# A change to a kernel

A Trainium2 kernel in raw Bass. Each change is traced through the code before it is run; then its result is given, and at the end why.

## The inputs

The reference program's inputs, by name, type and shape:

~~~text
x: float32 [64, 128, 512]
ctx_2048: float32 [64, 128, 512]
mask_BxS2_bk0: bool [64, 128]
L0_ffn_G: float32 [512, 8]
L0_ffn_gate_w: float32 [8, 64, 512]
L0_ffn_up_w: float32 [8, 64, 512]
L0_ffn_down_w: float32 [8, 512, 64]
L0_ffn_lora_A: float32 [8, 16, 512]
L0_ffn_lora_B: float32 [8, 512, 16]
~~~

## The kernel

This version passes the check below. Parts that the changes do not touch are left out, as marked.

~~~python
from contextlib import ExitStack
import numpy as np
import concourse.bass as bass
from concourse import mybir
F32 = mybir.dt.float32
F32R = mybir.dt.float32r
BF16 = mybir.dt.bfloat16
I32 = mybir.dt.int32
U32 = mybir.dt.uint32
U8 = mybir.dt.uint8
ALU = mybir.AluOpType
ACT = mybir.ActivationFunctionType
AX = mybir.AxisListType
B, S, D = 64, 128, 512
P = 128
KD = D // P
E, FE, R = 8, 64, 16
TOK = B * S
EPS = 1e-5
BIG = 1e30
SCALE = 1.0 / np.sqrt(float(D))
TB = 4
NB = B // TB
EP = E - 1
REGION = TOK + 2 * P
PADS = [REGION * e + P for e in range(EP)]
FIRST = [at + P for at in PADS]
NOWHERE = EP * REGION
ROWS = NOWHERE + P
XW, SHIFT, RSTD, W1, ROW1, W2, ROW2, TOKEN = 520, 512, 513, 514, 515, 516, 517, 518
ZW = D + XW
NQ = TOK // P + EP - 1
GU = 2 * FE + R
WE = KD * GU
Q = FE // 2
KG = 3 * Q
assert 2 * R == Q
BA = 11
KA = TB * BA - (EP - 1)
COVER = TB * BA + 2 * EP
KEPT = 64
assert COVER <= NQ
GP = 32
# ... lines 44 to 49 left out
RX, RC, RE = 11, 6, 16
assert RC % 2 == 0
CG, CT = D, D + E
# ... lines 53 to 55 left out
IDENT, BEFORE, BASE, ROW0, LAST0, IOTA, NEXT, PART, SIGN, LOW, IDS, STRIPS = np.cumsum(
    [0, P, P, 2 * E, 2 * E, 2 * E, E, SEG, 1, 1, 1, TB]).tolist()
NCONST = STRIPS + 2 * E
def xattn_moe(nc, x, cc, mask, wg, dn, g, consts, out):
    with ExitStack() as stack:
        def sb_of(held, name, shape, dt=F32):
            return held.enter_context(nc.sbuf_tensor(name, [P] + shape, dt))
        def sb(name, shape, dt=F32):
            return sb_of(stack, name, shape, dt)
        def sem(name):
            return stack.enter_context(nc.semaphore(name))
        def bank(name):
            return stack.enter_context(nc.psum_tensor(name, [P, 512], F32))
        bank0, bank1, bank2, bank3 = (bank(f"bank{i}") for i in range(4))
# ... lines 70 to 76 stand in the diff
        dn_a, dn_b = sb("dn_a", [E, WE], F32R), sb("dn_b", [E, WE], F32R)
        wg_flat, a_flat, b_flat = (w[:].rearrange("p e f -> p (e f)") for w in (wg_sb, dn_a, dn_b))
        g_sb, g_mean, avg = sb("g_sb", [KD, E]), sb("g_mean", [E]), sb("avg", [P])
# ... lines 80 to 86 stand in the diff
        t1 = sb("t1", [2, KG])
        z_own = sb("z_own", [RO, ZW])
        hT = sb("hT", [2, KD, P])
        th, gg = sb("th", [2, FE]), sb("gg", [2, KG])
        ggT_a, ggT_b = sb("ggT_a", [2, P], F32R), sb("ggT_b", [2, P], F32R)
        Z = 16
        counts, filled, n_blocks = sb("counts", [2, E], I32), sb("filled", [2, E], I32), sb("n_blocks", [2, E], I32)
        left_i, total127, filled128 = sb("left_i", [2, E], I32), sb("total127", [2, E]), sb("filled128", [2, E])
        n_left, scan = sb("n_left", [2, E]), [sb(f"scan{i}", [2, Z + SEG]) for i in range(2)]
        starts, past, picked = sb("starts", [2, SEG + 1]), sb("past", [2, SEG]), sb("picked", [2, SEG])
        row_at, jump, jumps = sb("row_at", [2, SEG + 1]), sb("jump", [2, SEG]), sb("jumps", [2])
        bounds, over = sb("bounds", [2, SEG + 1]), sb("over", [2])
        lanes, skip = sb("lanes", [2, COVER - KA], BF16), sb("skip", [2, COVER - KA], I32)
        expert, table, table_i = sb("expert", [2]), sb("table", [4]), sb("table_i", [4, NQ], I32)
        with ExitStack() as sweep:
            dn_hi = sb_of(sweep, "dn_hi", [2, D])
            x_sb = sb_of(sweep, "x_sb", [RX, D])
            cc_sb = sb_of(sweep, "cc_sb", [RC, CW])
# ... lines 105 to 111 stand in the diff
            prob, rowsum, rinv = sb_of(sweep, "prob", [2, S]), sb_of(sweep, "rowsum", [2, 1]), sb_of(sweep, "rinv", [2, 1])
            pT = sb_of(sweep, "pT", [2, S])
# ... lines 114 to 123 stand in the diff
            slot = q % RI
            return z_own[:, slot, :] if slot < RO else z_shared[:, slot - RO, :]
        x1_rows = nc.dram_tensor("x1_rows", (ROWS, XW), F32).ap()
        z_rows = nc.dram_tensor("z_rows", (ROWS, ZW), F32).ap()
        x_loaded = [sem(f"x_loaded{i}") for i in range(RX)]
        cc_loaded = [sem(f"cc_loaded{i}") for i in range(RC)]
        const_loaded, g_loaded, wg_loaded, dn_loaded, dn_hi_ready, dn_low_left, dn_ready = map(
# ... lines 131 to 150 stand in the diff
        lanes_done, skip_ready = sem("lanes_done"), sem("skip_ready")
        padded = [sem(f"padded{k}") for k in range(2)]
        row_loaded = [sem(f"row_loaded{i}") for i in range(RI)]
        row_left = [sem(f"row_left{i}") for i in range(RI)]
        h_ready, hT_done, hT_ready, gu_done, th_ready, t1_ready, gg_ready, ggT_done, hi_ready, lo_ready, again, y_done, z_ready = map(
            sem, ("h_ready", "hT_done", "hT_ready", "gu_done", "th_ready", "t1_ready", "gg_ready", "ggT_done", "hi_ready", "lo_ready",
                  "again", "y_done", "z_ready"))
        def dn_part(i):
            return (dn_a, dn_b)[i % 2][:, i // 2, 0:D]
        def left(q, ring):
            return 16 * (q // ring)
# ... lines 162 to 171 stand in the diff
            return 0 <= t - stage < B
        def in_tick(t, stage):
# ... lines 174 to 176 left out
        def _(sp):
# ... lines 178 to 181 left out
            def load_cc(n):
                if n >= RC:
                    sp.wait_ge(readout_done, n - RC + 1)
                sp.dma_start(cc_sb[:, n % RC, :], cc[n]).then_inc(cc_loaded[n % RC], 16)
# ... lines 186 to 191 left out
            load_cc(1)
            load_x(5)
            load_cc(2)
            load_x(6)
            load_cc(3)
            load_x(7)
            load_x(8)
# ... lines 199 to 217 stand in the diff
                first = sp.value_load(table_i[KEPT:KEPT + 1, 2 + k, at:at + 1], min_val=0, max_val=ROWS - P)
                if q >= RI:
# ... lines 220 to 224 left out
            def scattered(batches):
                for i in range(RE // TB):
                    sp.wait_ge(x1_scattered[i], all_left(batches, i, RE // TB) * TB)
# ... lines 228 to 230 left out
            sp.wait_ge(tabT_ready, 1)
# ... lines 232 to 250 left out
        def _(pe):
            def turn_x(n):
# ... lines 253 to 255 left out
                for k in range(KD):
                    mm = pe.transpose(xT_ps[:, k * P:(k + 1) * P], xn[:, n % 2, k * P:(k + 1) * P], ident)
                mm.then_inc(xT_done, 1)
            def by_feature(n, k, width):
                at = CT + k * (S + E)
                return cc_sb[:, n % RC, at:at + width]
            def scores(n):
# ... lines 263 to 271 left out
                for k in range(KD):
                    mm = pe.matmul(sc_ps[:, 0:S + E], xnT[:, n % 2, k, :], by_feature(n, k, S + E), start=False, stop=(k == KD - 1))
                mm.then_inc(scores_done, 1)
            def strips_by_g(i):
# ... lines 276 to 281 left out
                for k in range(0, KD, 2):
                    for j in range(4):
                        mm = pe.matmul(rd_ps[0][j * GP:(j + 1) * GP, 0:S], g_strip[:, k + j % 2, :], by_feature(2 * i + j // 2, k + j % 2, S),
# ... lines 285 to 289 left out
            def mean_g():
                pe.wait_ge(avg_set, 1)
                pe.wait_ge(g_loaded, 16)
                for k in range(KD):
                    mm = pe.matmul(pT_ps[:, GMEAN:GMEAN + E], avg[:], g_sb[:, k, :], start=(k == 0), stop=(k == KD - 1))
                mm.then_inc(mean_done, 1)
            def turn_prob(n):
# ... lines 297 to 299 left out
                pe.transpose(pT_ps[:, 0:S], prob[:, n % 2, :], ident).then_inc(pT_done, 1)
            def readout(n):
                pe.wait_ge(pT_ready, n + 1)
                pe.wait_ge(prod_ready, n // 2 + 1)
                if n >= 2:
                    pe.wait_ge(logit_ready, n - 1)
# ... lines 306 to 339 stand in the diff
                    pe.matmul(rd_ps[1][:, 512:512 + P], ones[:], ones[:], start=True, stop=True)
            pe.wait_ge(ones_set, 1)
# ... lines 342 to 344 left out
            pe.matmul(rt_ps[:, 0:B], any_sb[0:B, :].broadcast_to([B, P]), ident[0:B, 0:B], start=True, stop=True).then_inc(valid_done, 1)
            warm_up(WARM[1])
            for t in range(SWEEP):
                if in_sweep(t, 1):
# ... lines 349 to 368 left out
            def turn_h(q):
# ... lines 370 to 375 left out
                for k in range(KD):
                    mm = pe.transpose(hT_ps[q % 2][:, k * P:(k + 1) * P], rows_of(q)[:, k * P:(k + 1) * P], ident)
                mm.then_inc(hT_done, 1)
            def expert_at(q):
                k, at = divmod(q, NQ)
# ... lines 381 to 385 left out
            def gate_up(q, at):
# ... lines 387 to 389 left out
                for k in range(KD):
                    mm = pe.matmul(gu_ps[q % 2][:, 0:GU], hT[:, q % 2, k, :], wg_flat[:, bass.ds(at + k * GU, GU)], start=(k == 0), stop=(k == KD - 1))
# ... lines 392 to 408 left out
            for t in range(TICKS):
                turn, into, gated, back = (in_tick(t, i) for i in range(4))
# ... lines 411 to 424 left out
                if back is not None:
                    down(back, experts.pop(back))
                if t == RANKED:
                    rank(NB - 1)
                if t == SHARED:
                    total(NB)
                if t == TABLE:
                    turn_table(1, KA, NQ)
# ... lines 433 to 439 stand in the diff
                act.wait_ge(xT_done, n + 1)
                if n >= 2:
# ... lines 442 to 448 left out
            def keep_part(n):
# ... lines 450 to 453 left out
                act.activation(xg[:, n % 2, :], sc_ps[:, S:S + E], ACT.Copy, scale=std1[:, m % 2, b:b + 1]).then_inc(part_ready, 1)
# ... lines 455 to 459 left out
            def keep_prod(i):
                slot = 2 * i % RC
                act.wait_ge(prod_done, i + 1)
# ... lines 463 to 469 stand in the diff
                               bias=norm[:, m % 2, 0, b, 0:1]).then_inc(xn_ready, 1)
            def down_hi(i):
                act.wait_ge(dn_loaded, 16 * (i + 1))
                if i >= 2:
                    act.wait_ge(dn_ready, i - 1)
                act.activation(dn_hi[:, i % 2, :].bitcast(F32R), dn_part(i).bitcast(F32), ACT.Copy, scale=const_sb[:, SIGN:SIGN + 1]).then_inc(dn_hi_ready, 1)
            def down_left(i):
                act.wait_ge(dn_hi_ready, i + 1)
                act.activation(dn_part(i).bitcast(F32), dn_part(i).bitcast(F32), ACT.Copy, scale=const_sb[:, LOW:LOW + 1]).then_inc(dn_low_left, 1)
# ... lines 479 to 498 left out
            act.copy(valid[:], rt_ps[:, 0:B]).then_inc(valid_ready, 1)
            act.wait_ge(valid_ready, 1)
            for t in range(SWEEP):
# ... lines 502 to 505 left out
                if in_sweep(t, 0):
                    keep_xT(t)
                if in_sweep(t, 1):
                    keep_part(t - 1)
                    softmax_exp(t - 1)
                if in_sweep(t, -1):
                    normalise_x(t + 1)
                if in_sweep(t, 1) and t % 2 == 1:
# ... lines 514 to 523 stand in the diff
                act.activation(row[:, 0:D], row[:, D:2 * D], ACT.Identity, scale=row[:, D + RSTD:D + RSTD + 1],
                               bias=row[:, D + SHIFT:D + SHIFT + 1]).then_inc(h_ready, 1)
# ... lines 526 to 542 left out
            for t in range(TICKS):
# ... lines 544 to 552 left out
                if t == SHARED - 1:
                    router_exp(NB - 1)
        @block.vector
        def _(dve):
            def stats_x(n):
                dve.wait_ge(x_loaded[n % RX], 16 * (n // RX + 1))
                if n >= 2:
                    dve.wait_ge(mv1_ready, n - 1)
# ... lines 561 to 570 stand in the diff
                dve.memset(bias[:], 0.0).then_inc(bias_ready, 1)
                dve.wait_ge(any_ready, 1)
                dve.wait_ge(bias_ready, 1)
                dve.tensor_scalar(bias[0:B, 0:S], mask_sb[0:B, :], any_sb[0:B, :], BIG, ALU.subtract, ALU.mult).then_inc(bias_ready, 1)
            def mask_scores(n):
# ... lines 576 to 578 left out
                dve.tensor_tensor_reduce(masked[:, n % 2, :], sc_ps[:, 0:S], zeros[:], -SCALE, 3e38, ALU.add, ALU.min,
# ... lines 580 to 585 left out
            def add_readout(n):
# ... lines 587 to 592 left out
                dve.scalar_tensor_tensor(out=xe[:, n % RE, 0:D], in0=rd_ps[n % 2][:, RD:RG], scalar=rinv[:, n % 2, :], in1=x_sb[:, n % RX, :],
                                         op0=ALU.mult, op1=ALU.add).then_inc(x1_ready, 1)
            def stats_x1(n):
                dve.wait_ge(x1_ready, n + 1)
                if n >= 2:
                    dve.wait_ge(mv2_ready, n - 1)
                dve.bn_stats(st2[:, n % 2, :], xe[:, n % RE, 0:D]).then_inc(st2_done, 1)
# ... lines 600 to 607 stand in the diff
                m, b = divmod(n, TB)
                dve.wait_ge(part_ready, n + 1)
# ... lines 610 to 613 left out
                dve.scalar_tensor_tensor(out=lg[:, m % 2, b, :], in0=rd_ps[n % 2][:, RG:RG + E], scalar=rinv[:, n % 2, :], in1=xg[:, n % 2, :],
                                         op0=ALU.mult, op1=ALU.add).then_inc(logit_ready, 1)
            def slots_of(m):
                at = TB * m % RE
                return slice(at, at + TB)
            def best(n):
                m, b = divmod(n, TB)
                dve.wait_ge(logit_ready, n + 1)
                if m >= 2 and b == 0:
                    dve.wait_ge(gap_step, 2 * (m - 1))
# ... lines 624 to 630 left out
            def choose_pair(m):
                first, second = which[:, m % 2, :, 0], which[:, m % 2, :, 1]
                dve.wait_ge(which_ready, TB * m + TB)
                if m >= 1:
                    dve.wait_ge(turn_step, 2 * m)
                    dve.wait_ge(hot_ready, m)
                dve.tensor_tensor(pair[:, :, 0], first, second, ALU.min)
                dve.tensor_tensor(pair[:, :, 1], first, second, ALU.max)
                dve.tensor_tensor(turned[:], first, second, ALU.is_gt).then_inc(pair_ready, 1)
# ... lines 640 to 647 stand in the diff
            def locate_place(m):
                counted = rt_ps[:, 0:TB * 2 * E]
                dve.wait_ge(count_done, m + 1)
# ... lines 651 to 657 stand in the diff
                with nc.allow_low_precision(reason="one row number and zeros, exact in float32"):
                    dve.tensor_reduce(xe[:, slots_of(m), ROW1:ROW2 + 1:2].bitcast(I32), place[:], AX.X, ALU.add).then_inc(row_ready, 1)
            def weigh_sum(m):
                dve.wait_ge(lexp_ready, m + 1)
                dve.tensor_reduce(lsum[:], lexp[:, :, 0:E], AX.X, ALU.add).then_inc(lsum_ready, 1)
            def weigh_inverse(m):
                dve.wait_ge(lsum_ready, m + 1)
                dve.reciprocal(linv[:], lsum[:]).then_inc(linv_ready, 1)
            def weigh_row(m):
                own = slots_of(m)
                dve.wait_ge(linv_ready, m + 1)
# ... lines 669 to 674 stand in the diff
                dve.wait_ge(mean_ready, 1)
                dve.tensor_tensor(g_strip[:, :, 0:E], g_sb[:], g_mean[:].rearrange("p (k e) -> p k e", k=1).broadcast_to([P, KD, E]), ALU.subtract).then_inc(g_centred, 1)
            EARLY, LATE = 4, 26
            q_here = const_sb[:, PART:PART + 1]
# ... lines 679 to 689 stand in the diff
                dve.tensor_scalar(scan[0][:, :, Z:Z + E], filled[:], 1.0, None, ALU.mult).then_inc(tab_step, 1)
# ... lines 691 to 697 stand in the diff
                dve.tensor_scalar(n_blocks[:], left_i[:], 7, None, ALU.logical_shift_right).then_inc(tab_step, 1)
                dve.wait_ge(tab_step, 19)
                dve.tensor_scalar(n_left[:], n_blocks[:], 1.0, None, ALU.mult).then_inc(tab_step, 1)
            def late_blocks():
                two, others = (scan[0][:, :, Z + i * E:Z + (i + 1) * E] for i in (1, 2))
                dve.tensor_scalar(scan[0][:, :, Z:Z + E], filled[:], 1.0, None, ALU.mult).then_inc(tab_step, 1)
                dve.wait_ge(tab_step, 20)
                dve.tensor_scalar(two, n_left[:], 2.0, None, ALU.min).then_inc(tab_step, 1)
                dve.scalar_tensor_tensor(out=starts[:, :, E:2 * E], in0=n_left[:], scalar=-float(P), in1=total127[:], op0=ALU.mult, op1=ALU.add).then_inc(tab_step, 1)
                dve.wait_ge(tab_step, 23)
                dve.tensor_tensor(others, n_left[:], two, ALU.subtract).then_inc(tab_step, 1)
                dve.tensor_tensor(starts[:, :, E:2 * E], starts[:, :, E:2 * E], per_pass(LAST0, E), ALU.add).then_inc(tab_step, 1)
                dve.wait_ge(tab_step, 25)
                dve.scalar_tensor_tensor(out=starts[:, :, 2 * E:SEG], in0=two, scalar=float(P), in1=starts[:, :, E:2 * E], op0=ALU.mult, op1=ALU.add).then_inc(tab_step, 1)
# ... lines 712 to 738 left out
            def overlap():
# ... lines 740 to 744 left out
                dve.tensor_tensor(jump[:], jump[:], past[:], ALU.mult).then_inc(tab_step, 1)
                dve.wait_ge(tab_step, 44)
                dve.tensor_reduce(over[:], jump[:], AX.X, ALU.add).then_inc(tab_step, 1)
            def overlap_lanes():
                dve.wait_ge(tab_step, 45)
                dve.wait_ge(table_ready, 4)
                dve.tensor_tensor(over[:], over[:], table[:, 2:4], ALU.subtract).then_inc(tab_step, 1)
                dve.wait_ge(tab_step, 46)
                dve.tensor_scalar(over[:], over[:], 0.0, float(P), ALU.max, ALU.min).then_inc(tab_step, 1)
                dve.wait_ge(tab_step, 47)
                for k in range(2):
                    dve.tensor_scalar(lanes[:, k, :], ident[:, KA:COVER], over[:, k:k + 1], None, ALU.mult).then_inc(tab_step, 1)
            def keep_skip():
                dve.wait_ge(lanes_done, 1)
                dve.tensor_scalar(skip[:].rearrange("p k q -> p (k q)"), rt_ps[:, OVER:OVER + 2 * (COVER - KA)], q_here, float(ROWS),
                                  ALU.is_gt, ALU.mult).then_inc(skip_ready, 1)
# ... lines 761 to 768 stand in the diff
            dve.memset(scan[1][:], 0.0).then_inc(tab_set, 1)
            dve.memset(starts[:], float(NOWHERE)).then_inc(tab_set, 1)
# ... lines 771 to 779 left out
            for t in range(SWEEP):
                if in_sweep(t, 1):
                    mask_scores(t - 1)
                if in_sweep(t, 2):
# ... lines 784 to 793 stand in the diff
                    choose_hot((t - 6) // TB)
                if in_sweep(t, 8) and (t - 8) % TB == 0:
                    locate_row((t - 8) // TB)
                if in_sweep(t, 9) and (t - 9) % TB == 0:
# ... lines 798 to 800 left out
                ahead = read_ahead(t)
# ... lines 802 to 809 left out
                for n in ahead[1:]:
                    stats_x(n)
                    mean_x(n)
                if t == 1:
                    dve.wait_ge(tab_set, 4)
                    dve.wait_ge(const_loaded, 16)
                    dve.tensor_copy(starts[:, :, 0:E], per_pass(ROW0, E)).then_inc(tab_set, 1)
# ... lines 817 to 822 stand in the diff
                if t == TALLY + 1:
                    filled_blocks()
# ... lines 825 to 862 left out
            def add_expert(q):
# ... lines 864 to 870 left out
                dve.scalar_tensor_tensor(out=row[:, D:2 * D], in0=y_ps[q % 2][:], scalar=row[:, weight:weight + 1], in1=row[:, D:2 * D],
                                         op0=ALU.mult, op1=ALU.add).then_inc(z_ready, 1)
            dve.memset(t1[:, :, Q:2 * Q], 2.0)
            for t in range(TICKS):
                into, part, back = (in_tick(t, i) for i in (1, 2, 3))
# ... lines 876 to 880 left out
                if back is not None:
                    add_expert(back)
                if t == RANKED + 1:
                    locate_place(NB - 1)
# ... lines 885 to 890 stand in the diff
                    late_counts()
                if t == SHARED + 2 * PACE:
# ... lines 893 to 901 left out
                if t == TABLE:
                    keep_table(1, KA, NQ)
# ... lines 904 to 906 left out
                    overlap_lanes()
                if t == SKIP:
# ... lines 909 to 962 stand in the diff
                pool.wait_ge(gap_step, 2 * m + 2)
                pool.wait_ge(pair_ready, m + 1)
                pool.tensor_tensor(lexp[:, :, E], lexp[:, :, 1], turned[:], ALU.mult).then_inc(turn_step, 1)
                pool.wait_ge(turn_step, 2 * m + 1)
                pool.tensor_tensor(lexp[:, :, E + 1], lexp[:, :, 1], lexp[:, :, E], ALU.subtract).then_inc(turn_step, 1)
# ... lines 968 to 974 stand in the diff
                                        bounds_check=ROWS - 1, oob_is_err=False).then_inc(x1_scattered[m % (RE // TB)], 16)
            def down_parts(i):
                pool.wait_ge(dn_low_left, i + 1)
                pool.tensor_tensor(dn_part(i), dn_part(i).bitcast(F32), dn_hi[:, i % 2, :], ALU.add).then_inc(dn_ready, 1)
# ... lines 979 to 987 left out
            pool.memset(ones[:], 1.0).then_inc(ones_set, 1)
            pool.memset(nhalf[:], -0.5).then_inc(set_up, 1)
            pool.memset(avg[:], 1.0 / D).then_inc(avg_set, 1)
            pool.memset(xe[:, :, TOKEN + 1:XW], 0.0)
            pool.memset(pad[:], 0.0).then_inc(pad_set, 1)
            pool.wait_ge(set_up, 1)
            for i in range(len(early)):
# ... lines 995 to 1000 stand in the diff
                    pool.wait_ge(x1_ready, min(t - 2, B))
# ... lines 1002 to 1019 stand in the diff
                    scatter_x1(B - TB + q // 3)
def kernel(x, ctx_2048, mask_BxS2_bk0, L0_ffn_G, L0_ffn_gate_w, L0_ffn_up_w, L0_ffn_down_w, L0_ffn_lora_A, L0_ffn_lora_B):
# ... lines 1022 to 1026 left out
    by_feature = ctx.transpose(0, 2, 1).reshape(B, KD, P, S).transpose(0, 2, 1, 3)
# ... lines 1028 to 1033 left out
    back = np.stack([np.concatenate([down[:Q], lora_b, lora_b, down[Q:], again], 0) for again in (down[:Q], down[Q:])], 1)
# ... lines 1035 to 1048 left out
    for j in range(4):
        at = STRIPS + j // 2 * E
# ... lines 1051 to 1058 left out
~~~

## The check

Each version is built for the chip and then run in the instruction-level simulator with its race detector on. The run must end, and the outputs must be finite and agree with the reference within bounds. A version can fail by a data race, a semaphore race, a deadlock, NaN or inf, wrong values, a read of memory that it has not written, or a refusal by the build. The simulator fills memory that was never written with NaN and refuses most reads of bytes that still belong to an earlier tile.

## Change 1, to the kernel above

~~~diff
--- before.py
+++ after.py
@@ -70,7 +70,7 @@
         rd_ps = [stack.enter_context(nc.psum_tensor(f"rd{i}", [P, 1024], F32)) for i in range(2)]
         RD, RG = 256, 768
         xT_ps, sc_ps, pT_ps, rt_ps = bank0, bank1, bank2, bank3
-        GMEAN, TOTAL, TABLES, OVER, PROD = 128, 64, 128, 320, 128
+        GMEAN, TABLES, OVER, PROD = 128, (64, 256), 448, 128
         hT_ps, gu_ps = (bank0, bank1), (bank2, rd_ps[0][:, 512:1024])
         gT_ps, y_ps = rd_ps[0][:, 0:512], (rd_ps[1][:, 0:512], rd_ps[1][:, 512:1024])
         wg_sb = sb("wg_sb", [E, WE])
@@ -80,7 +80,7 @@
         g_strip, g_parts = sb("g_strip", [KD, GP]), sb("g_parts", [S])
         const_sb = sb("const_sb", [NCONST])
         ident = const_sb[:, IDENT:IDENT + P]
-        before, ones, tile_of = sb("before", [P], BF16), sb("ones", [P], BF16), sb("tile_of", [B], BF16)
+        before, after, ones, tile_of = sb("before", [P], BF16), sb("after", [P], BF16), sb("ones", [P], BF16), sb("tile_of", [B], BF16)
         base = sb("base", [2 * E], BF16)
         nhalf = sb("nhalf", [2, TB])
         pad, zeros = sb("pad", [ZW]), sb("zeros", [S])
@@ -105,7 +105,7 @@
             mask_sb, any_sb = sb_of(sweep, "mask_sb", [S], U8), sb_of(sweep, "any_sb", [1])
             bias, valid = sb_of(sweep, "bias", [S + E], BF16), sb_of(sweep, "valid", [B])
             st1, mv, var = sb_of(sweep, "st1", [2, 6]), sb_of(sweep, "mv", [2, 2, TB, 2]), sb_of(sweep, "var", [2, TB])
-            neg, norm = sb_of(sweep, "neg", [2, TB]), sb_of(sweep, "norm", [2, 2, TB, 2])
+            neg, norm = sb_of(sweep, "neg", [2, TB]), sb_of(sweep, "norm", [2, 1, TB, 2])
             std1, xg, lg = sb_of(sweep, "std1", [2, TB]), sb_of(sweep, "xg", [2, E]), sb_of(sweep, "lg", [2, TB, E])
             xn, xnT = sb_of(sweep, "xn", [2, D]), sb_of(sweep, "xnT", [2, KD, P])
             masked, rowmin = sb_of(sweep, "masked", [2, S]), sb_of(sweep, "rowmin", [2, 1])
@@ -114,10 +114,9 @@
             xe = sb_of(sweep, "xe", [RE, XW])
             st2 = sb_of(sweep, "st2", [2, 6])
             top, which = sb_of(sweep, "top", [2, TB, E]), sb_of(sweep, "which", [2, TB, E], U32)
-            sums = sb_of(sweep, "sums", [3, 2 * E])
             lexp, lsum, linv = sb_of(sweep, "lexp", [TB, E + 2]), sb_of(sweep, "lsum", [TB]), sb_of(sweep, "linv", [TB])
             pair, turned = sb_of(sweep, "pair", [TB, 2]), sb_of(sweep, "turned", [TB])
-            hot = sb_of(sweep, "hot", [2, TB + 1, 2 * E], BF16)
+            hot = sb_of(sweep, "hot", [2, TB, 2 * E], BF16)
             place = sb_of(sweep, "place", [TB, 2, E])
         z_shared = sb("z_shared", [RS, ZW])
         def rows_of(q):
@@ -131,20 +130,21 @@
             sem, ("const_loaded", "g_loaded", "wg_loaded", "dn_loaded", "dn_hi_ready", "dn_low_left", "dn_ready"))
         mask_loaded = sem("mask_loaded")
         set_up, ones_set, pad_set, before_ready = sem("set_up"), sem("ones_set"), sem("pad_set"), sem("before_ready")
-        st1_done, mv1_ready, norm_step, xn_ready = map(sem, ("st1_done", "mv1_ready", "norm_step", "xn_ready"))
+        st1_done, mv1_ready, early_step, norm_step, xn_ready = map(sem, ("st1_done", "mv1_ready", "early_step", "norm_step", "xn_ready"))
+        x_var_ready, x_scale_ready, x_norm_ready = map(sem, ("x_var_ready", "x_scale_ready", "x_norm_ready"))
         xT_done, xnT_ready, scores_done = map(sem, ("xT_done", "xnT_ready", "scores_done"))
         any_ready, valid_done, valid_ready, bias_ready = map(sem, ("any_ready", "valid_done", "valid_ready", "bias_ready"))
         masked_ready, prob_ready, rinv_ready = map(sem, ("masked_ready", "prob_ready", "rinv_ready"))
         pT_done, pT_ready, readout_done, x1_ready = map(sem, ("pT_done", "pT_ready", "readout_done", "x1_ready"))
-        st2_done, mv2_ready, kept_norm = map(sem, ("st2_done", "mv2_ready", "kept_norm"))
+        st2_done, mv2_ready = map(sem, ("st2_done", "mv2_ready"))
         avg_set, mean_done, mean_ready, g_centred = map(sem, ("avg_set", "mean_done", "mean_ready", "g_centred"))
         strips_done, strips_ready, prod_done, prod_ready, part_ready, logit_ready = map(
             sem, ("strips_done", "strips_ready", "prod_done", "prod_ready", "part_ready", "logit_ready"))
-        seen_step = sem("seen_step")
+        after_set = sem("after_set")
         top_ready, which_ready, pair_ready, gap_step, turn_step, lexp_ready, hot_ready = map(
             sem, ("top_ready", "which_ready", "pair_ready", "gap_step", "turn_step", "lexp_ready", "hot_ready"))
-        lsum_ready, linv_ready, count_done, place_ready, row_ready, seen_ready, token_ready, weight_ready = map(
-            sem, ("lsum_ready", "linv_ready", "count_done", "place_ready", "row_ready", "seen_ready", "token_ready", "weight_ready"))
+        lsum_ready, linv_ready, count_done, place_ready, row_ready, token_ready, weight_ready = map(
+            sem, ("lsum_ready", "linv_ready", "count_done", "place_ready", "row_ready", "token_ready", "weight_ready"))
         x1_scattered = [sem(f"x1_scattered{i}") for i in range(RE // TB)]
         total_done, tab_set, tab_step, table_ready, tabT_done, tabT_ready = map(
             sem, ("total_done", "tab_set", "tab_step", "table_ready", "tabT_done", "tabT_ready"))
@@ -162,10 +162,8 @@
         def all_left(n, slot, ring):
             return 16 * len(range(slot, n, ring))
         early = [(0, 1), (1, 2), (2, TB), (TB, TB + 2), (TB + 2, 2 * TB)]
-        def norm_steps(m):
-            return 5 * len(early) + 5 * (m + 1) - max(0, m + 3 - NB)
-        def x_norm_steps(n):
-            return next((5 * (i + 1) for i, (lo, hi) in enumerate(early) if n < hi), norm_steps(n // TB - 2))
+        def early_group(n):
+            return next(i for i, (lo, hi) in enumerate(early) if n < hi)
         def read_ahead(t):
             return {0: [], 1: [4, 5], 2: [6, 7], 3: [8, 9]}.get(t, [t + 6] if t + 6 < B else [])
         def in_sweep(t, stage):
@@ -199,19 +197,21 @@
             load_cc(4)
             load_x(9)
             load_x(10)
+            load_cc(5)
             sp.wait_ge(pad_set, 2)
             for n in range(5, B):
+                if n + 1 < B:
+                    load_cc(n + 1)
                 if n + 6 < B:
                     load_x(n + 6)
-                load_cc(n)
-                if n % 4 == 0 and n // 4 - 2 in range(E):
-                    e = n // 4 - 2
+                if n % 6 == 1 and (n - 7) // 6 in range(E):
+                    e = (n - 7) // 6
                     sp.dma_start(wg_sb[:, e, :], wg[:, e, :]).then_inc(wg_loaded, 16)
-                if n % 4 == 2 and n // 4 - 2 in range(E):
-                    at = (PADS + [NOWHERE])[n // 4 - 2]
+                if n % 6 == 4 and (n - 10) // 6 in range(E):
+                    at = (PADS + [NOWHERE])[(n - 10) // 6]
                     sp.dma_start(x1_rows[at:at + P, :], pad[:, D:ZW]).then_inc(padded[0], 16)
-                if n % 2 == 1 and (n - 9) // 2 in range(2 * E):
-                    i = (n - 9) // 2
+                if n % 3 == 0 and (n - 6) // 3 in range(2 * E):
+                    i = (n - 6) // 3
                     sp.dma_start(dn_part(i).bitcast(F32), dn[:, i % 2, i // 2, :]).then_inc(dn_loaded, 16)
             def load_block(q):
                 k, at = divmod(q, NQ)
@@ -306,34 +306,38 @@
                     pe.wait_ge(x1_ready, n - 1)
                 pe.matmul(rd_ps[n % 2][:, RD:512], pT[:, n % 2, :], cc_sb[:, n % RC, 0:512 - RD], start=True, stop=True)
                 pe.matmul(rd_ps[n % 2][:, 512:RG + E], pT[:, n % 2, :], cc_sb[:, n % RC, 512 - RD:CT], start=True, stop=True).then_inc(readout_done, 1)
+            def add_rest(m):
+                pe.wait_ge(place_ready, m + 1)
+                if m == 0:
+                    pe.wait_ge(after_set, 1)
+                counted, chosen = rt_ps[:, 0:TB * 2 * E], hot[:, m % 2, :, :].rearrange("p b f -> p (b f)")
+                mm = pe.matmul(counted, after[:], chosen, start=False, stop=False, skip_group_check=True)
+                for ahead in range(1, TB):
+                    mm = pe.matmul(counted[:, 0:(TB - ahead) * 2 * E], ones[:], chosen[:, ahead * 2 * E:], start=False, stop=(ahead == TB - 1), skip_group_check=True)
+                return mm
             def rank(m):
-                i, width = m % 2, 2 * E
-                counted = rt_ps[:, 0:TB * width]
+                counted, chosen = rt_ps[:, 0:TB * 2 * E], hot[:, m % 2, :, :].rearrange("p b f -> p (b f)")
                 pe.wait_ge(hot_ready, m + 1)
-                pe.wait_ge(seen_ready, m + 1)
                 if m == 0:
                     pe.wait_ge(before_ready, 3)
-                if m >= 1:
-                    pe.wait_ge(place_ready, m)
-                if m == BA:
+                    pe.matmul(counted, ones[:], base[:].rearrange("p (b f) -> p b f", b=1).broadcast_to([P, TB, 2 * E]), start=True, stop=False, skip_group_check=True)
+                elif m == BA:
                     pe.wait_ge(tab_step, 1)
-                if m > BA:
-                    pe.wait_ge(tabT_ready, 1)
-                chosen = hot[:, i, 0:TB, :].rearrange("p b f -> p (b f)")
-                pe.matmul(counted, ones[:], base[:].rearrange("p (b f) -> p b f", b=1).broadcast_to([P, TB, width]), start=True, stop=False)
-                pe.matmul(counted, before[:], chosen, start=False, stop=False)
+                else:
+                    if m > BA:
+                        pe.wait_ge(tabT_ready, 1)
+                    add_rest(m - 1)
+                mm = pe.matmul(counted, before[:], chosen, start=False, stop=False, skip_group_check=True)
                 for back in range(1, TB):
-                    pe.matmul(counted[:, back * width:], ones[:], chosen[:, 0:(TB - back) * width], start=False, stop=False)
-                pe.matmul(counted, ones[:], hot[:, i, TB:TB + 1, :].broadcast_to([P, TB, width]), start=False, stop=True).then_inc(count_done, 1)
+                    mm = pe.matmul(counted[:, back * 2 * E:], ones[:], chosen[:, 0:(TB - back) * 2 * E], start=False, stop=(back == TB - 1), skip_group_check=True)
+                mm.then_inc(count_done, 1)
             def total(m):
-                pe.wait_ge(seen_ready, m + 1)
-                pe.wait_ge(place_ready, m)
-                pe.matmul(rt_ps[:, TOTAL:TOTAL + 2 * E], ones[:], hot[:, m % 2, TB, :], start=True, stop=True).then_inc(total_done, 1)
+                add_rest(m - 1).then_inc(total_done, 1)
             def turn_table(i, lo, hi):
                 pe.wait_ge(table_ready, 2 * i + 2)
                 for k in range(4):
-                    at = TABLES + k * (hi - lo)
-                    mm = pe.matmul(rt_ps[:, at:at + hi - lo], table[:, k:k + 1].broadcast_to([P, P]), ident[:, lo:hi], start=True, stop=True)
+                    at = TABLES[i] + k * (hi - lo)
+                    mm = pe.matmul(rt_ps[:, at:at + hi - lo], table[:, k:k + 1].broadcast_to([P, P]), ident[:, lo:hi], start=False, stop=True, skip_group_check=True)
                 mm.then_inc(tabT_done, 1)
             def warm_up(n):
                 for _ in range(n):
@@ -433,7 +437,7 @@
                 if t == SKIP:
                     pe.wait_ge(tab_step, 49)
                     pe.wait_ge(tabT_ready, 2)
-                    pe.matmul(rt_ps[:, OVER:OVER + 2 * (COVER - KA)], ones[:], lanes[:].rearrange("p k q -> p (k q)"), start=True, stop=True).then_inc(lanes_done, 1)
+                    pe.matmul(rt_ps[:, OVER:OVER + 2 * (COVER - KA)], ones[:], lanes[:].rearrange("p k q -> p (k q)"), start=False, stop=True, skip_group_check=True).then_inc(lanes_done, 1)
         @block.scalar
         def _(act):
             def keep_xT(n):
@@ -463,7 +467,10 @@
                 act.copy(cc_sb[:, slot:slot + 2, CG:CT], rd_ps[0][:, PROD:PROD + 2 * E].rearrange("p (n e) -> p n e", n=2)).then_inc(prod_ready, 1)
             def normalise_x(n):
                 m, b = divmod(n, TB)
-                act.wait_ge(norm_step, x_norm_steps(n))
+                if m < 2:
+                    act.wait_ge(early_step, 5 * early_group(n) + 5)
+                else:
+                    act.wait_ge(x_norm_ready, 2 * (m - 1))
                 if n >= 2:
                     act.wait_ge(xT_done, n - 1)
                 act.activation(xn[:, n % 2, :], x_sb[:, n % RX, :], ACT.Identity, scale=norm[:, m % 2, 0, b, 1:2],
@@ -514,10 +521,10 @@
                     keep_strips((t - 1) // 2)
                 if in_sweep(t, 8) and (t - 8) % TB == 0:
                     router_exp((t - 8) // TB)
-                if t % 2 == 1 and (t - 15) // 2 in range(2 * E):
-                    down_hi((t - 15) // 2)
-                if t % 2 == 0 and (t - 16) // 2 in range(2 * E):
-                    down_left((t - 16) // 2)
+                if t % 3 == 1 and (t - 10) // 3 in range(2 * E):
+                    down_hi((t - 10) // 3)
+                if t % 3 == 2 and (t - 11) // 3 in range(2 * E):
+                    down_left((t - 11) // 3)
             def normalise(q):
                 row = rows_of(q)
                 act.wait_ge(row_loaded[q % RI], 16 * (q // RI + 1))
@@ -561,10 +568,27 @@
                 dve.bn_stats(st1[:, n % 2, :], x_sb[:, n % RX, :]).then_inc(st1_done, 1)
             def mean_x(n):
                 m, b = divmod(n, TB)
-                if m >= 2:
-                    dve.wait_ge(norm_step, x_norm_steps(n - 2 * TB))
+                if m in (2, 3):
+                    dve.wait_ge(early_step, 5 * early_group(n - 2 * TB) + 5)
+                if m >= 4:
+                    dve.wait_ge(x_norm_ready, 2 * (m - 3))
                 dve.wait_ge(st1_done, n + 1)
                 dve.bn_aggr(mv[:, m % 2, 0, b, :], st1[:, n % 2, :]).then_inc(mv1_ready, 1)
+            def x_var(m):
+                dve.wait_ge(mv1_ready, TB * (m + 1))
+                if m >= 3:
+                    dve.wait_ge(x_scale_ready, m - 2)
+                    dve.wait_ge(x_norm_ready, 2 * (m - 2))
+                else:
+                    dve.wait_ge(early_step, 5 * len(early))
+                dve.tensor_scalar(var[:, 0, :], mv[:, m % 2, 0, :, 1], EPS, None, ALU.add).then_inc(x_var_ready, 1)
+            def x_norm(m):
+                dve.wait_ge(x_scale_ready, m - 1)
+                dve.wait_ge(x_var_ready, m - 1)
+                dve.wait_ge(part_ready, TB * (m - 1))
+                dve.scalar_tensor_tensor(out=norm[:, m % 2, 0, :, 0], in0=mv[:, m % 2, 0, :, 0], scalar=-1.0, in1=norm[:, m % 2, 0, :, 1],
+                                         op0=ALU.mult, op1=ALU.mult).then_inc(x_norm_ready, 1)
+                dve.tensor_tensor(std1[:, m % 2, :], var[:, 0, :], norm[:, m % 2, 0, :, 1], ALU.mult).then_inc(x_norm_ready, 1)
             def mask_rows():
                 dve.wait_ge(mask_loaded, 16)
                 dve.tensor_reduce(any_sb[0:B, :], mask_sb[0:B, :], AX.X, ALU.max).then_inc(any_ready, 1)
@@ -600,8 +624,7 @@
             def mean_x1(n):
                 m, b = divmod(n, TB)
                 if m >= 2:
-                    dve.wait_ge(norm_step, norm_steps(m - 2))
-                    dve.wait_ge(kept_norm, m - 1)
+                    dve.wait_ge(norm_step, 4 * (m - 1))
                 dve.wait_ge(st2_done, n + 1)
                 dve.bn_aggr(mv[:, m % 2, 1, b, :], st2[:, n % 2, :]).then_inc(mv2_ready, 1)
             def add_logits(n):
@@ -640,8 +663,8 @@
             def choose_hot(m):
                 dve.wait_ge(pair_ready, m + 1)
                 if m >= 2:
-                    dve.wait_ge(seen_ready, m)
-                dve.tensor_tensor(hot[:, m % 2, 0:TB, :].rearrange("p b (k e) -> p b k e", k=2),
+                    dve.wait_ge(count_done, m)
+                dve.tensor_tensor(hot[:, m % 2, :, :].rearrange("p b (k e) -> p b k e", k=2),
                                   pair[:].rearrange("p b (k o) -> p b k o", o=1).broadcast_to([P, TB, 2, E]),
                                   const_sb[:, IOTA:IOTA + E].rearrange("p (b k e) -> p b k e", b=1, k=1).broadcast_to([P, TB, 2, E]),
                                   ALU.is_equal).then_inc(hot_ready, 1)
@@ -651,7 +674,7 @@
                 dve.wait_ge(hot_ready, m + 1)
                 if m >= 1:
                     dve.wait_ge(row_ready, m)
-                dve.tensor_tensor(place[:].rearrange("p b k e -> p (b k e)"), counted, hot[:, m % 2, 0:TB, :].rearrange("p b f -> p (b f)"),
+                dve.tensor_tensor(place[:].rearrange("p b k e -> p (b k e)"), counted, hot[:, m % 2, :, :].rearrange("p b f -> p (b f)"),
                                   ALU.mult).then_inc(place_ready, 1)
             def locate_row(m):
                 dve.wait_ge(place_ready, m + 1)
@@ -669,6 +692,8 @@
                 dve.scalar_tensor_tensor(out=xe[:, own, W1:W2 + 1:2], in0=lexp[:, :, E:E + 2], scalar=0.5,
                                          in1=linv[:].rearrange("p (b o) -> p b o", o=1).broadcast_to([P, TB, 2]),
                                          op0=ALU.mult, op1=ALU.mult).then_inc(weight_ready, 1)
+            def number(m):
+                dve.tensor_scalar(xe[:, slots_of(m), TOKEN].bitcast(I32), const_sb[:, IDS:IDS + TB], float(TB * P * m), None, ALU.add).then_inc(token_ready, 1)
             def centre_g():
                 dve.wait_ge(mean_done, 1)
                 dve.tensor_copy(g_mean[:], pT_ps[:, GMEAN:GMEAN + E]).then_inc(mean_ready, 1)
@@ -679,11 +704,11 @@
             def per_pass(at, n):
                 return const_sb[:, at:at + 2 * n].rearrange("p (k e) -> p k e", k=2)
             def tally():
-                return rt_ps[:, TOTAL:TOTAL + 2 * E].rearrange("p (k e) -> p k e", k=2)
+                return rt_ps[:, 0:2 * E].rearrange("p (k e) -> p k e", k=2)
             def filled_blocks():
                 dve.wait_ge(tab_set, 5)
                 dve.wait_ge(total_done, 1)
-                dve.tensor_scalar(counts[:], tally(), 0.0, None, ALU.add).then_inc(tab_step, 1)
+                dve.tensor_tensor(counts[:], tally(), per_pass(ROW0, E), ALU.subtract).then_inc(tab_step, 1)
                 dve.wait_ge(tab_step, 1)
                 dve.tensor_scalar(filled[:], counts[:], 7, None, ALU.logical_shift_right).then_inc(tab_step, 1)
                 dve.wait_ge(tab_step, 2)
@@ -691,7 +716,7 @@
                 dve.tensor_scalar(filled128[:], filled[:], -float(P), None, ALU.mult).then_inc(tab_step, 1)
             def late_counts():
                 dve.wait_ge(total_done, 2)
-                dve.tensor_scalar(total127[:], tally(), float(P - 1), None, ALU.add).then_inc(tab_step, 1)
+                dve.tensor_tensor(total127[:], tally(), per_pass(LAST0, E), ALU.subtract).then_inc(tab_step, 1)
                 dve.wait_ge(tab_step, 17)
                 dve.tensor_tensor(left_i[:], total127[:], filled128[:], ALU.add).then_inc(tab_step, 1)
                 dve.wait_ge(tab_step, 18)
@@ -761,8 +786,7 @@
             def keep_table(i, lo, hi):
                 dve.wait_ge(tabT_done, i + 1)
                 dve.tensor_copy(table_i[KEPT:KEPT + 1, :, lo:hi],
-                                rt_ps[KEPT:KEPT + 1, TABLES:TABLES + 4 * (hi - lo)].rearrange("p (k q) -> p k q", k=4)).then_inc(tabT_ready, 1)
-            dve.memset(hot[:, 0, TB, :], 0.0).then_inc(seen_ready, 1)
+                                rt_ps[KEPT:KEPT + 1, TABLES[i]:TABLES[i] + 4 * (hi - lo)].rearrange("p (k q) -> p k q", k=4)).then_inc(tabT_ready, 1)
             dve.memset(zeros[:], 0.0)
             dve.memset(g_strip[:, :, E:GP], 0.0).then_inc(g_centred, 1)
             dve.memset(scan[0][:], 0.0).then_inc(tab_set, 1)
@@ -784,10 +808,13 @@
                     row_weights(t - 2)
                 if in_sweep(t, 6) and (t - 6) % TB == 0:
                     choose_pair((t - 6) // TB)
+                if t % TB == 2 and t // TB + 1 in range(2, NB):
+                    x_norm(t // TB + 1)
                 if in_sweep(t, 8) and (t - 8) % TB == 0:
                     locate_place((t - 8) // TB)
                 if in_sweep(t, 9) and (t - 9) % TB == 0:
                     weigh_inverse((t - 9) // TB)
+                    number((t - 9) // TB)
                 if in_sweep(t, 3):
                     stats_x1(t - 3)
                 if in_sweep(t, 6) and (t - 6) % TB == 0:
@@ -817,6 +844,9 @@
                 if in_sweep(t, 2):
                     best(t - 2)
                     add_readout(t - 2)
+                if t % TB == 1 and t // TB + 1 in range(2, NB):
+                    x_var(t // TB + 1)
+                if in_sweep(t, 2):
                     which_best(t - 2)
                 if in_sweep(t, 8) and (t - 8) % TB == 0:
                     weigh_sum((t - 8) // TB)
@@ -885,6 +915,7 @@
                     locate_row(NB - 1)
                 if t == SHARED:
                     weigh_sum(NB - 1)
+                    number(NB - 1)
                     weigh_inverse(NB - 1)
                     weigh_row(NB - 1)
                 if t == SHARED + PACE:
@@ -909,54 +940,43 @@
                     keep_skip()
         @block.gpsimd
         def _(pool):
-            def steps(done, par, half, b):
-                pool.tensor_scalar(var[:, half, b], mv[:, par, half, b, 1], EPS, None, ALU.add).then_inc(norm_step, 1)
-                pool.tensor_scalar(neg[:, half, b], mv[:, par, half, b, 0], -1.0, None, ALU.mult).then_inc(norm_step, 1)
-                pool.wait_ge(norm_step, done + 2)
-                pool.tensor_tensor(norm[:, par, half, b, 1], var[:, half, b], nhalf[:, half, b], ALU.pow).then_inc(norm_step, 1)
-                pool.wait_ge(norm_step, done + 3)
-                pool.tensor_tensor(norm[:, par, half, b, 0], neg[:, half, b], norm[:, par, half, b, 1], ALU.mult).then_inc(norm_step, 1)
-                if half.start == 0:
-                    pool.tensor_tensor(std1[:, par, b], var[:, 0, b], norm[:, par, 0, b, 1], ALU.mult).then_inc(norm_step, 1)
             def early_norms(i):
                 lo, hi = early[i]
-                m, b = divmod(lo, TB)
+                m, b, done = lo // TB, slice(lo % TB, lo % TB + hi - lo), 5 * i
                 pool.wait_ge(mv1_ready, hi)
                 if i >= 1:
-                    pool.wait_ge(norm_step, 5 * i)
-                steps(5 * i, m % 2, slice(0, 1), slice(b, b + hi - lo))
+                    pool.wait_ge(early_step, done)
+                pool.tensor_scalar(var[:, 0, b], mv[:, m, 0, b, 1], EPS, None, ALU.add).then_inc(early_step, 1)
+                pool.tensor_scalar(neg[:, 0, b], mv[:, m, 0, b, 0], -1.0, None, ALU.mult).then_inc(early_step, 1)
+                pool.wait_ge(early_step, done + 2)
+                pool.tensor_tensor(norm[:, m, 0, b, 1], var[:, 0, b], nhalf[:, 0, b], ALU.pow).then_inc(early_step, 1)
+                pool.wait_ge(early_step, done + 3)
+                pool.tensor_tensor(norm[:, m, 0, b, 0], neg[:, 0, b], norm[:, m, 0, b, 1], ALU.mult).then_inc(early_step, 1)
+                pool.tensor_tensor(std1[:, m, b], var[:, 0, b], norm[:, m, 0, b, 1], ALU.mult).then_inc(early_step, 1)
+            def x_scale(m):
+                pool.wait_ge(x_var_ready, m - 1)
+                pool.wait_ge(xn_ready, TB * (m - 1))
+                pool.tensor_tensor(norm[:, m % 2, 0, :, 1], var[:, 0, :], nhalf[:, 0, :], ALU.pow).then_inc(x_scale_ready, 1)
             def norms(m):
                 own = slice(TB * m % RE, TB * m % RE + TB)
                 pool.wait_ge(mv2_ready, TB * m + TB)
-                pool.wait_ge(norm_step, norm_steps(m - 1))
-                if m + 2 < NB:
-                    pool.wait_ge(mv1_ready, TB * (m + 3))
-                    pool.wait_ge(xn_ready, TB * (m + 1))
-                    pool.wait_ge(part_ready, TB * (m + 1))
-                steps(norm_steps(m - 1), m % 2, slice(0 if m + 2 < NB else 1, 2), slice(0, TB))
-                pool.wait_ge(norm_step, norm_steps(m))
-                pool.tensor_scalar(xe[:, own, SHIFT:RSTD + 1], norm[:, m % 2, 1, :, :], 1.0, None, ALU.mult).then_inc(kept_norm, 1)
-                pool.tensor_scalar(xe[:, own, TOKEN].bitcast(I32), const_sb[:, IDS:IDS + TB], float(TB * P * m), None, ALU.add).then_inc(token_ready, 1)
-            def seen(m):
-                mine = hot[:, m % 2, :, :]
-                pool.wait_ge(hot_ready, m + 1)
                 if m >= 1:
-                    pool.wait_ge(count_done, m)
-                    pool.wait_ge(seen_step, 2 * m)
-                pool.tensor_tensor(sums[:, 0:2, :], mine[:, 0:2, :], mine[:, 2:4, :], ALU.add).then_inc(seen_step, 1)
-                pool.wait_ge(seen_step, 2 * m + 1)
-                pool.tensor_tensor(sums[:, 2, :], sums[:, 0, :], sums[:, 1, :], ALU.add).then_inc(seen_step, 1)
-                pool.wait_ge(seen_step, 2 * m + 2)
-                with nc.allow_low_precision(reason="counts of at most B tokens are exact in bf16"):
-                    pool.tensor_tensor(hot[:, 1 - m % 2, TB, :], sums[:, 2, :], mine[:, TB, :], ALU.add).then_inc(seen_ready, 1)
+                    pool.wait_ge(norm_step, 4 * m)
+                pool.tensor_scalar(var[:, 1, :], mv[:, m % 2, 1, :, 1], EPS, None, ALU.add).then_inc(norm_step, 1)
+                pool.tensor_scalar(neg[:, 1, :], mv[:, m % 2, 1, :, 0], -1.0, None, ALU.mult).then_inc(norm_step, 1)
+                pool.wait_ge(norm_step, 4 * m + 2)
+                pool.tensor_tensor(xe[:, own, RSTD], var[:, 1, :], nhalf[:, 1, :], ALU.pow).then_inc(norm_step, 1)
+                pool.wait_ge(norm_step, 4 * m + 3)
+                pool.tensor_tensor(xe[:, own, SHIFT], neg[:, 1, :], xe[:, own, RSTD], ALU.mult).then_inc(norm_step, 1)
             def gaps(m):
                 mine = top[:, m % 2, :, :]
-                pool.wait_ge(norm_step, norm_steps(m))
+                own = slice(TB * m % RE, TB * m % RE + TB)
+                pool.wait_ge(norm_step, 4 * m + 4)
                 if m >= 1:
                     pool.wait_ge(weight_ready, m)
                 pool.tensor_tensor(lexp[:, :, 0:E], mine, mine[:, :, 0:1].broadcast_to([P, TB, E]), ALU.subtract).then_inc(gap_step, 1)
                 pool.wait_ge(gap_step, 2 * m + 1)
-                pool.tensor_tensor(lexp[:, :, 0:E], lexp[:, :, 0:E], norm[:, m % 2, 1, :, 1:2].broadcast_to([P, TB, E]), ALU.mult).then_inc(gap_step, 1)
+                pool.tensor_tensor(lexp[:, :, 0:E], lexp[:, :, 0:E], xe[:, own, RSTD:RSTD + 1].broadcast_to([P, TB, E]), ALU.mult).then_inc(gap_step, 1)
             def rows_at(row, at):
                 return bass.IndirectOffsetOnAxis(ap=row[:, at:at + 1].bitcast(I32), axis=0)
             def turn_gaps(m):
@@ -968,7 +988,7 @@
             def scatter_x1(n):
                 m, row = n // TB, xe[:, n % RE, :]
                 pool.wait_ge(row_ready, m + 1)
-                pool.wait_ge(kept_norm, m + 1)
+                pool.wait_ge(norm_step, 4 * m + 4)
                 pool.wait_ge(token_ready, m + 1)
                 pool.wait_ge(weight_ready, m + 1)
                 pool.indirect_dma_start(out=x1_rows[:, :], out_offset=rows_at(row, ROW1), in_=row, in_offset=None,
@@ -995,6 +1015,7 @@
                 early_norms(i)
             pool.wait_ge(pad_set, 1)
             pool.wait_ge(const_loaded, 16)
+            pool.tensor_scalar(after[:], const_sb[:, BEFORE:BEFORE + P], -1.0, 1.0, ALU.mult, ALU.add).then_inc(after_set, 1)
             pool.tensor_scalar(pad[:, D + ROW2:D + TOKEN + 1].bitcast(I32), const_sb[:, PART:PART + 1].broadcast_to([P, 2]), float(ROWS), None, ALU.add).then_inc(pad_set, 1)
             for t in range(SWEEP):
                 if in_sweep(t, 10):
@@ -1002,18 +1023,18 @@
                     scatter_x1(t - 10)
                 if in_sweep(t, 6) and (t - 6) % TB == 0:
                     norms((t - 6) // TB)
+                if t % TB == 1 and t // TB + 1 in range(2, NB):
+                    x_scale(t // TB + 1)
                 if in_sweep(t, 7) and (t - 7) % TB == 0:
                     gaps((t - 7) // TB)
                     turn_gaps((t - 7) // TB)
-                    seen((t - 7) // TB)
-                if t % 2 == 1 and (t - 17) // 2 in range(2 * E):
-                    down_parts((t - 17) // 2)
+                if t % 3 == 0 and (t - 12) // 3 in range(2 * E):
+                    down_parts((t - 12) // 3)
             for n in range(SWEEP - 10, B - TB):
                 scatter_x1(n)
             norms(NB - 1)
             gaps(NB - 1)
             turn_gaps(NB - 1)
-            seen(NB - 1)
             for q in range(2 * NQ):
                 scatter_block(q)
                 if q % 3 == 2 and q // 3 in range(TB):
~~~

### Trace

1. The diff in order.
- TABLES becomes (64, 256), OVER 448, TOTAL goes: columns of bank3 (`rt_ps`).
- `after` [P] BF16 is new. `norm` shrinks to one half, `sums` goes, `hot` loses its fifth row.
- Semaphores: `early_step`, `x_var_ready`, `x_scale_ready`, `x_norm_ready` and `after_set` arrive; `kept_norm`, `seen_step` and `seen_ready` go.
- SP: `load_cc` runs one token earlier; wg, pad and dn loads move to periods 6, 6 and 3.
- PE: `rank` keeps one running accumulation in `rt_ps[:, 0:64]`; `add_rest`, `total`, tables and OVER use start=False.
- ACT: new waits in `normalise_x`; down_hi/down_left every third tick.
- DVE: `x_var`, `x_norm`, `number`; `tally` now reads columns 0:16 and subtracts constants.
- Pool: `x_scale`, shorter `norms`, `gaps` from `xe`, no `seen`, down_parts every third tick.

2. Column layout of bank3. KA = 44-6 = 38, COVER = 58, NQ = 70. Counts take 0:64. Table 0 takes 4*38 = 152, so 64:216. Table 1 takes 4*32 = 128, so 256:384. OVER takes 40, so 448:488. All are disjoint and inside 512.

3. Do start=False writes land on set bits? The Trainium skill's PSUM page says a start clears bits over the whole 2 KiB bank for the written quadrants. `rank(0)` has the only printed start=True in this bank after `valid_done`, on all 128 partitions. Columns 64 and up are then clear, and each table and OVER region is written once, so each overwrites. If a later start had remained in `turn_table`, counts would be lost; none does. Closed.

4. Arithmetic of the running count. After `rank(m)` block b holds base + earlier batches + `before`*c[b] + ones*c[<b]. `add_rest` adds `after`*c[b], where `after` = -1*before + 1. For ahead = 1..3 it adds ones*chosen[b+ahead] to columns 0:(4-ahead)*16. The sum is ones*c[all] in every block. For m=1, `add_rest(0)` runs before the new terms. At m=11, `total(11)` has already run `add_rest(10)`, and `elif m == BA` skips it. m=12 adds batch 11; `total(16)` adds batch 15. No batch is added twice or missed. Values stay at or below 59136, counts included, exact in fp32.

5. What does `tally` give? Columns 0:16 hold base + total. `per_pass(ROW0, E)` is subtracted for counts, which needs ROW0 to equal the summed base. For total127, LAST0 must be base-127. The old starts formula, -128*n_left + count + 127 + LAST0, ends at base + count exactly when that holds, which agrees. The constants' lines are left out, including the entries for the never-used expert of each pass; that remains a modest risk.

6. Bank order between PE and DVE. `add_rest(m-1)` waits `place_ready` m, so `locate_place(m-1)` has read. `rank(11)` waits `tab_step` 1, after the tally read. Ranks beyond 11 wait `tabT_ready` 1. `total(16)` waits `place_ready` 16. Could `hot` be overwritten early? `choose_hot(m)` waits `count_done` m, from the last matmul of `rank(m-1)`; matmuls complete in order, so `add_rest(m-2)` is done. For m=12 that reader is `total(11)`, issued before `rank(11)`. `after` is covered by `after_set` at `add_rest(0)`.

7. `x_var(m)` runs at DVE tick 4m-3: m=2 at t=5, m=15 at t=57. It needs `mv1_ready` 4(m+1); `read_ahead(5)` = [11], giving 12, and `read_ahead(57)` = [63], giving 64. The hidden lines 802-809 must handle ahead[0], but the printed loop over ahead[1:] and this position fit that. It rewrites `var[:, 0]`: m=2 waits early 25; m=3 waits `x_scale_ready` 1 and `x_norm_ready` 2, both readers of batch 2.

8. `x_scale(2)` waits `x_var_ready` 1 and `xn_ready` 4, so tokens 0..3 have used `norm[:, 0]`. `x_norm(2)` waits `x_scale_ready` 1 and `part_ready` 4, freeing `std1[:, 0]`. `normalise_x(8)` waits `x_norm_ready` 2; m=15 waits 28, the final value. `mean_x(16)` at t=10 waits `x_norm_ready` 2, set at t=6. For m=2,3 it waits the matching early group. Is there a cycle? Pool at 4m-3 first waits `x1_ready` 4m-5, which DVE gives at 4m-4, ahead of `x_norm` at 4m-2. Its scatter of batch m-4 needs `number` at 4m-7. No cycle appears.

9. `norms(m)` makes four increments: waits 4m, 4m+2, 4m+3. `mean_x1` waits 4(m-1), the end of `norms(m-2)`. `gaps` reads `xe` RSTD after 4m+4. The scatter waits 4m+4 and `token_ready`. Is the old `xe` slot free at m=4? `norms` waits `mv2_ready`, which follows `add_readout` into that slot; the scatter wait there is in left-out lines. `number` follows the same DVE writes, and sits beside `weigh_inverse` in both sweep and SHARED, so it runs 16 times.

10. SP: cc 5 is loaded before the loop, then 6..63; slot 0 waits `readout_done` 1, needing no x beyond 10. wg at n=7..49, pads at 10..52, dn at 6..51: 8, 8 and 16 loads. `down_hi(15)` is at t=55, down_left 56, down_parts 57; `down_hi(i)` needs `down_parts(i-2)` at 3i+6, earlier.

11. dn_hi lies where `z_shared` begins, and now lives until t=57 rather than 47. Does a block load overwrite it? The SP wait is left out. `x_sb` lies in the same region, so a wait on `x1_ready` 64 is plausible; `best(60)` waits `gap_step` 28, from `gaps(13)` at t=59, after down_parts(15). Under that wait the order holds.

12. Operand legality. Pool touches only SBUF. `counts` takes one PSUM input and one SBUF input. `after` is 0/1, exact in bf16. Space: 256 bytes added, about 320 removed; `norm` and later sweep buffers move down only. The stop flag falls on a narrower matmul, but every changed one carries `skip_group_check`.

13. Weighing: nothing printed fails. The riskiest new access is the start=False accumulation over a shared bank, closed by `rank(0)`'s start and `pe.wait_ge(place_ready, m + 1)`. Remaining doubts are the hidden constants and the hidden gate on `z_shared`. The forecast is a pass.

Verdict before the run: it passes the check (chance of passing: 80 in 100).

### Result

The version passed the check. It also gave the right result on a Trainium2 chip.

## Why change 1 passed

A near version failed with a data race:

~~~text
PsumBankConflict: PSUM bank conflict (core 0): PE WRITE(bank3) and the earlier DVE READ(bank3) both use PSUM bank 3, partitions 64-95, and nothing orders them: the earlier instruction is DVE instruction #793 and engine PE is only synchronized with DVE instructions through #791.
Prior Instruction I-17129 : DVE TensorCopy wait:S[tabT_done]>=1 out=[dt.int32@table_i_set+17920:[[280, 1], [70, 4], [1, 38]]] in=[dt.float32@bank3_set+32896:[[512, 1], [1, 152]]]  update:S[tabT_ready]++1
[cut]
~~~

From that version to this one (the hunks that bear on the fault; 4 others are left out):

~~~diff
--- before.py
+++ after.py
@@ -325,7 +325,7 @@
                     pe.wait_ge(tab_step, 1)
                 else:
+                    if m > BA:
+                        pe.wait_ge(tabT_ready, 1)
                     add_rest(m - 1)
-                if m > BA:
-                    pe.wait_ge(tabT_ready, 1)
                 mm = pe.matmul(counted, before[:], chosen, start=False, stop=False, skip_group_check=True)
                 for back in range(1, TB):
~~~

The new `add_rest(m - 1)` starts writing columns 0:64 of bank3 before `rank` reaches its old first matmul. For m = 12 that could meet `keep_table(0, ...)`, where DVE reads the same bank.

The passing version has `if m > BA: pe.wait_ge(tabT_ready, 1)` above `add_rest(m - 1)`; the near version had it below. DVE I-17129 waits for `tabT_done` and reads partition 64 from column 128, 152 columns wide (32896 = 64*512 + 128), then raises `tabT_ready`. The message says PE was synchronized only through DVE #791, while the read is #793. It does not name the PE instruction; the first matmul of `add_rest(11)` is likely. `place_ready` 12 orders `locate_place(11)`, not the later table read.

The deciding rule is on the Trainium skill's PSUM page and in the message: two engines on one bank and one 32-partition quadrant need an order, even at different columns. Here the ranges are 0:64 and 128:280, and they still conflict. Moving the wait is the change that orders this pair.

The trace in hindsight. The forecast was right. Step 6 decided it: it states that ranks beyond 11 wait for `tabT_ready` 1, though it never shows that the wait stands before `add_rest`, the point that the near version's report turns on. Step 13 names only `place_ready` as the closing wait, which leaves the table read uncovered. One remark in step 12 does not hold: it says that `norm` and later sweep buffers move down only, but `after` adds 256 bytes ahead of the whole sweep region, while the 320 bytes come off only at `norm`, `sums` and `hot`. With buffers placed in the order of the code, `norm` itself moves up by 256 bytes, and only `place`, the sweep buffer after `hot`, ends lower, by 64. The forecast did not rest on it. Steps 5, 7, 9 and 11 leaned on left-out lines or a guess: the constants, `ahead[0]`, the `xe` slot gate and the `z_shared` gate. The pass and the right chip result settle those doubts for this version.

To carry over. When new matmuls are put at the front of a PSUM accumulation sequence, check that every wait covering another engine's read anywhere in that bank and quadrant stands before the first new matmul, not only before the old first one.
